# A change to a kernel

A Trainium2 kernel in Tile. Each change is traced through the code before it is run; then its result is given, and at the end why.

## The inputs

From the reference program:

~~~python
kernel_name = 'mk_recurrent_d2_jaxref_r8_4446d7'
~~~

The reference program's inputs, by name, type and shape:

~~~text
L0_attn_x: float32 [32, 256, 128]
L0_attn_Wq1: float32 [128, 128]
L0_attn_Wk1: float32 [128, 128]
L0_attn_Wq2: float32 [128, 128]
L0_attn_Wk2: float32 [128, 128]
L0_attn_Wv: float32 [128, 128]
L0_attn_Wout: float32 [128, 128]
L0_ffn_gate_w: float32 [128, 8]
L0_ffn_bias: float32 [8]
L0_ffn_up_w: float32 [8, 128, 512]
L0_ffn_up_b: float32 [8, 512]
L0_ffn_down_w: float32 [8, 512, 128]
L0_ffn_down_b: float32 [8, 128]
L0_ffn_sw_up: float32 [128, 512]
L0_ffn_sb_up: float32 [512]
L0_ffn_sw_down: float32 [512, 128]
L0_ffn_sb_down: float32 [128]
L1_attn_q_w: float32 [128, 128]
L1_attn_k_w: float32 [128, 128]
L1_attn_v_w: float32 [128, 128]
L1_attn_o_w: float32 [128, 128]
L1_attn_o_b: float32 [128]
L1_attn_unity_scale: float32 []
L1_ffn_wg: float32 [128, 8]
L1_ffn_w1: float32 [8, 128, 512]
L1_ffn_b1: float32 [8, 512]
L1_ffn_w2: float32 [8, 512, 128]
L1_ffn_b2: float32 [8, 128]
~~~

## The kernel

This version passes the check below. Parts that the changes do not touch are left out, as marked.

~~~python
from contextlib import ExitStack
from itertools import chain
from types import SimpleNamespace
import concourse.bass as bass
import concourse.tile as tile
from concourse import mybir
from concourse.bass_utils import run_bass_kernel_spmd
from concourse.masks import make_identity, make_upper_triangular
from concourse._compat import with_exitstack
F32 = mybir.dt.float32
BF16 = mybir.dt.bfloat16
I32 = mybir.dt.int32
AF = mybir.ActivationFunctionType
ALU = mybir.AluOpType
AX = mybir.AxisListType
PSUM = bass.MemoryType.PSUM
DRAM = bass.MemoryType.DRAM
P = 128
S = 256
NH = 16
D = 8
E = 8
NX = E + 1
FF = 512
NFC = FF // P
PT = 512
TT = PT // P
NK = 124
QB = 64
NQB = S // QB
WG = 20
EDGE = 8
EPS = 1e-5
OFF = 1e30
SKIP = 1e6
TB = 256
ROW = P + 1
NW = FF + NFC * P + NFC + P
def bc(ap, axis, n):
    ap = ap.unsqueeze(axis)
    shape = list(ap.shape)
    shape[axis] = n
    return ap.to_broadcast(shape)
def some(g, n):
    for _ in range(n):
        next(g, None)
@with_exitstack
def model_kernel(ctx: ExitStack, tc: tile.TileContext, a: dict, out: bass.AP):
    nc = tc.nc
    B = a["x"].shape[0]
    T = B * S
    NT = T // P
    NP = T // PT
    EARLY = max(1, 11 * NP // 16)
    CAP = 2 * ((T + E - 1) // E)
    MT = min(512, CAP)
    NS = MT // P
    xin = a["x"].rearrange("b s c -> (b s) c").rearrange("(n p) c -> p n c", p=P)
    outv = out.rearrange("b s c -> (b s) c").rearrange("(n p) c -> p n c", p=P)
    const = ctx.enter_context(tc.tile_pool(name="const", bufs=1))
    dram = ctx.enter_context(tc.tile_pool(name="scratch", bufs=1, space=DRAM))
    NB = 2 * T // TB + E
    disp0 = dram.tile([NB * TB, ROW], F32, name="disp0")
    moe0 = dram.tile([2 * T, P], F32, name="moe0")
    part = dram.tile([NP, P, 2, TT, P], F32, name="part")
    x1 = dram.tile([NP, P, TT, P], F32, name="x1")
    disp = dram.tile([E * CAP, ROW], F32, name="disp")
    moe = dram.tile([2 * T, P], F32, name="moe")
    ident = const.tile([P, P], F32, name="ident")
    make_identity(nc, ident)
    identb = const.tile([P, P], BF16, name="identb")
    nc.vector.tensor_copy(identb, ident)
    minus = const.tile([P, TT], F32, name="minus")
    nc.gpsimd.memset(minus, -0.5)
    riota = const.tile([P, E], F32, name="riota")
    nc.gpsimd.iota(riota, [[-1, E]], base=E, channel_multiplier=0,
                   allow_small_or_imprecise_dtypes=True)
    hmask = const.tile([P, 4], F32, name="hmask")
    nc.sync.dma_start(hmask, a["hmask"])
    FAR = 4 * T
    xr = const.tile([P, NT, ROW], F32, name="xr")
# ... lines 82 to 84 left out
    logit = const.tile([P, NT, E], F32, name="logit")
    tri = const.tile([P, P], F32, name="tri")
    make_upper_triangular(nc, tri, val=1.0, diag=True)
    stri = const.tile([P, P], F32, name="stri")
    make_upper_triangular(nc, stri, val=1.0, diag=False)
    ones = const.tile([P, P], F32, name="ones")
    nc.gpsimd.memset(ones, 1.0)
    gate = const.tile([P, 2, NT], F32, name="gate")
    sidx = const.tile([P, 2, NT], I32, name="sidx")
    wg1 = const.tile([P, E], F32, name="wg1")
    nc.sync.dma_start(wg1, a["wg1"])
    wqkvo = const.tile([P, 4, P], F32, name="wqkvo")
    ob = const.tile([P, P], F32, name="ob")
    keymask = const.tile([P, NQB // 2, 4, NK], BF16, name="keymask")
    qscale = const.tile([P, 1], F32, name="qscale")
    def layernorm(pool, src, dst, n):
        st = pool.tile([P, n, 6], F32, tag="lnst", name="lnst")
        mv = pool.tile([P, n, 2], F32, tag="lnmv", name="lnmv")
# ... lines 103 to 105 left out
        rs = pool.tile([P, n], F32, tag="lnrs", name="lnrs")
        nc.vector.tensor_scalar(rs, mv[:, :, 1], EPS, None, ALU.add)
        nc.gpsimd.tensor_tensor(rs, rs, minus[:, :n], ALU.pow)
        nb = pool.tile([P, n], F32, tag="lnnb", name="lnnb")
# ... lines 110 to 113 left out
    SYNC = mybir.DependencyInfo(mybir.DependencyClass.Sync, mybir.DependencyReason.DATA)
    paced, breaths = [], []
    breath = const.tile([P, 1], F32, name="breath")
    def pace(start):
        if paced and len(paced) % 3 == 0:
            breaths.append(nc.gpsimd.memset(breath, 0.0).ins)
            for ins in paced[-3:]:
                tc.add_manual_dep(breaths[-1], ins.name, SYNC, reason="three at a time")
        ins = start()
        if breaths:
            tc.add_manual_dep(ins.ins, breaths[-1].name, SYNC, reason="three at a time")
        paced.append(ins.ins)
        return ins
    class Scatter:
        def __init__(self, name, dst):
            self.name, self.dst, self.all = name, dst, []
        def put(self, idx, rows, bound, order=pace):
            ins = order(lambda: nc.gpsimd.indirect_dma_start(
                out=self.dst[:, :], out_offset=bass.IndirectOffsetOnAxis(ap=idx, axis=0),
                in_=rows, in_offset=None, bounds_check=bound - 1, oob_is_err=False))
            tc.declare_no_dep(ins.ins, group=self.name, reason="no two write the same slot")
            tc.add_to_no_dep_group(self.name, ins.ins)
            self.all.append(ins.ins)
        def behind(self, ins):
            for w in self.all:
                tc.add_manual_dep(ins.ins, w.name, SYNC, reason="reads what all of them wrote")
    def at_once(start):
        return start()
    def places(pool, xd):
        n = xd.shape[1]
        to = pool.tile([P, n], I32, tag="to", name="to", bufs=4)
        nc.gpsimd.tensor_scalar(to, xd[:, :, P], -1.0, float(FAR), ALU.mult, ALU.add)
        return to
    def top2(pool, lg, n):
        ri = bc(riota, 1, n)
        found = []
        cur = lg
        for k in range(2):
            m = pool.tile([P, n], F32, tag=f"tkm{k}", name=f"tkm{k}")
            nc.vector.tensor_reduce(m, cur, AX.X, ALU.max)
            eq = pool.tile([P, n, E], F32, tag="tkeq", name="tkeq")
            nc.vector.tensor_tensor(eq, cur, bc(m, 2, E), ALU.is_equal)
            nc.vector.tensor_tensor(eq, eq, ri, ALU.mult)
            r = pool.tile([P, n], F32, tag=f"tkr{k}", name=f"tkr{k}")
            nc.vector.tensor_reduce(r, eq, AX.X, ALU.max)
            oh = pool.tile([P, n, E], F32, tag=f"tkoh{k}", name=f"tkoh{k}")
            nc.vector.tensor_tensor(oh, ri, bc(r, 2, E), ALU.is_equal)
            found.append((m, r, oh))
            if k == 0:
                rest = pool.tile([P, n, E], F32, tag="tkrest", name="tkrest")
                nc.vector.scalar_tensor_tensor(rest, oh, -OFF, lg, ALU.mult, ALU.add)
                cur = rest
        return found
    def counted(rp, pool, tag, oh0, oh1):
        NK2 = 2 * NT
        ohs = rp.tile([P, E, 2, NT], F32, name=f"{tag}ohs")
        for k, oh in enumerate((oh0, oh1)):
            nc.vector.tensor_copy(ohs[:, :, k, :], oh.rearrange("p n e -> p e n"))
        ohf = ohs.rearrange("p e k n -> p e (k n)")
        yield
        pst = pool(f"{tag}tot")
        for e in range(E):
            nc.tensor.matmul(pst[:NK2, e : e + 1], lhsT=ohf[:, e, :], rhs=ones[:, 0:1],
                             start=True, stop=True)
        tot = rp.tile([P, E], F32, name=f"{tag}tot")
        nc.vector.tensor_copy(tot[:NK2], pst[:NK2, :E])
        totb = rp.tile([P, E, P], F32, name=f"{tag}totb")
        nc.vector.tensor_copy(totb[:NK2], bc(tot[:NK2], 2, P))
        yield
        pos = []
        for i in range(2):
            ps = pool(f"{tag}pos").rearrange("p (e n) -> p e n", n=P)
            for e in range(4):
                o = ps[:, e, :NK2]
                nc.tensor.matmul(o, lhsT=tri, rhs=ohf[:, 4 * i + e, :], start=True, stop=False)
                nc.tensor.matmul(o, lhsT=totb[:NK2, 4 * i + e, :], rhs=stri[:NK2, :NK2],
                                 start=False, stop=True)
            pos.append(ps)
        return ohf, tot, pos
    def read(back, rows, moe, p):
        for k in range(2):
            t0 = k * T + p * PT
            get = nc.sync.dma_start(rows[:, k], moe[t0 : t0 + PT, :].rearrange("(n p) c -> p n c", p=P))
            back.behind(get)
    recent = {}
    def note(made):
        recent[made.ins.engine] = made.ins
        return made
    ORDER = mybir.DependencyInfo(mybir.DependencyClass.NoSync, mybir.DependencyReason.DATA)
    def inline(made):
        if mybir.EngineType.PE in recent:
            tc.add_manual_dep(made.ins, recent[mybir.EngineType.PE].name, ORDER, reason="in the order given")
        return note(made)
    def queued(engines):
        e = ExitStack()
        for engine in engines:
            if engine in recent:
                e.enter_context(tc.issue_after(recent[engine]))
        return e
    PE, DVE, ACT = mybir.EngineType.PE, mybir.EngineType.DVE, mybir.EngineType.Activation
    def whole(g):
        while True:
            try:
                next(g)
            except StopIteration as end:
                return end.value
    ps_m = ctx.enter_context(tc.tile_pool(name="ps_m", bufs=3, space=PSUM))
    ps_y = ctx.enter_context(tc.tile_pool(name="ps_y", bufs=1, space=PSUM))
    def mm_tile(name):
        return ps_m.tile([P, 512], F32, tag="mm", name=name)
    class Attention:
        def __init__(self, c, dst):
            self.ak = c.enter_context(tc.tile_pool(name="ak", bufs=2, side="right"))
            self.one = c.enter_context(tc.tile_pool(name="ao", bufs=1, side="right"))
            self.pa = None
            self.dst = dst
            self.seqs = [(p, b) for p in range(NP) for b in range(2)]
            self.xTs, self.vas = [], []
            for n in range(2):
                xT = self.one.tile([P, S + 2 * EDGE], F32, name=f"axT{n}")
                nc.gpsimd.memset(xT[:, :EDGE], 0.0)
                nc.gpsimd.memset(xT[:, S + EDGE :], 0.0)
                self.xTs.append(xT)
                va = self.one.tile([P, NQB, NH, D + 1], F32, name=f"ava{n}")
                nc.gpsimd.memset(va[:, :, :, D : D + 1], 1.0)
                self.vas.append(va)
            self.steps = self.all()
        def pm(self, name):
            return mm_tile(name)
        def prepare(self, n):
            ak = self.ak
            p, b = self.seqs[n]
            t0 = p * TT + 2 * b
            pst = self.pm("apst")
            for i in range(2):
                nc.tensor.transpose(pst[:, i * P : (i + 1) * P], xn[:, t0 + i, :], ident)
            xT = self.xTs[n % 2]
            nc.scalar.copy(xT[:, EDGE : EDGE + S], pst[:, :S])
            strided = xT[:, EDGE : EDGE + S : 4]
            xw = ak.tile([P, NQB, NK - QB], F32, tag="axw", name="axw")
            nc.vector.tensor_copy(xw.rearrange("p i (n f) -> p i n f", f=3),
                                  bass.AP(xT.tensor, xT[:, 1:].offset,
                                          [xT[:, :].ap[0], [QB, NQB], [4, WG], [1, 3]]))
            yield
            psq = self.pm("apsq")
            nc.tensor.matmul(psq[:, :S], lhsT=wqkvo[:, 0, :], rhs=xT[:, EDGE : EDGE + S],
                             start=True, stop=True)
            qT = ak.tile([P, S], F32, tag="aqT", name="aqT")
            nc.scalar.activation(qT, psq[:, :S], AF.Copy, scale=qscale)
            yield
            psk = self.pm("apsk")[:, : NQB * NK].rearrange("p (i k) -> p i k", k=NK)
            nc.tensor.matmul(psk[:, :, :QB], lhsT=wqkvo[:, 1, :], rhs=bc(strided, 1, NQB),
                             start=True, stop=True)
            nc.tensor.matmul(psk[:, :, QB:], lhsT=wqkvo[:, 1, :], rhs=xw, start=True, stop=True)
            kb = ak.tile([P, NQB, 4, NK], F32, tag="akb", name="akb")
            for j in (0, 2):
                nc.scalar.activation(kb[:, :, j, :], psk, AF.Copy, scale=hmask[:, j : j + 1])
                nc.vector.tensor_scalar(kb[:, :, j + 1, :], psk, hmask[:, j + 1 : j + 2], None, ALU.mult)
            yield
            psv = self.pm("apsv")
            nc.tensor.matmul(psv[:QB, :P], lhsT=strided, rhs=wqkvo[:, 2, :], start=True, stop=True)
            for i in range(NQB):
                nc.tensor.matmul(psv[QB:NK, i * P : (i + 1) * P], lhsT=xw[:, i, :], rhs=wqkvo[:, 2, :],
                                 start=True, stop=True)
            va = self.vas[n % 2]
            nc.vector.tensor_copy(va[:QB, :, :, 0:D],
                                  bc(psv[:QB, :P].rearrange("k (h d) -> k h d", d=D), 1, NQB))
            nc.vector.tensor_copy(va[QB:NK, :, :, 0:D],
                                  psv[QB:NK].rearrange("k (i h d) -> k i h d", d=D, h=NH))
            yield
            self.ready = qT, kb, va
        def scores(self, qT, kb, st, pr):
            views = []
            for g in range(4):
                sc = self.pa.tile([P, 512], F32, tag="psc", name="apsc", bufs=4)[:, : 4 * NK]
                nc.tensor.matmul(sc, lhsT=identb, rhs=keymask[:, st].rearrange("p j k -> p (j k)"),
                                 start=True, stop=False)
                views.append(sc)
            for u in range(2):
                i = 2 * st + u
                for g in range(4):
                    r = slice(32 * g, 32 * g + 32)
                    nc.tensor.matmul(views[g][u * QB : (u + 1) * QB, :],
                                     lhsT=qT[r, i * QB : (i + 1) * QB],
                                     rhs=kb[r, i].rearrange("p j k -> p (j k)"),
                                     start=False, stop=True)
            for g in range(4):
                sv = views[g].rearrange("p (j k) -> p j k", j=4)
                to = pr[:, 4 * g : 4 * g + 4, :]
                mx = self.ak.tile([P, 4], F32, tag="amx", name="amx", bufs=4)
                nc.vector.tensor_reduce(mx, sv, AX.X, ALU.max)
                note(nc.vector.tensor_tensor(to, sv, bc(mx, 2, NK), ALU.subtract))
                note(nc.scalar.activation(to, to, AF.Exp))
        def turn(self, g, pr):
            psT = self.pm("apsT").rearrange("p (j q) -> p j q", j=4)
            for j in range(4):
                nc.tensor.transpose(psT[:NK, j, :], pr[:, 4 * g + j, :], ident)
            pT = self.ak.tile([P, 4, P], F32, tag="apT", name="apT", bufs=3)
            nc.scalar.copy(pT[:NK], psT[:NK])
            return pT
        def values(self, va, st, g, pT, avv):
            for j in range(4):
                h = 4 * g + j
                for u in range(2):
                    nc.tensor.matmul(avv[u * QB : (u + 1) * QB, h, :],
                                     lhsT=pT[:NK, j, u * QB : (u + 1) * QB],
                                     rhs=va[:NK, 2 * st + u, h, :], start=True, stop=True)
        def project(self, o, dst):
            pso = self.pm("apso")[:, :P]
            nc.tensor.transpose(pso, o, ident)
            oT = self.ak.tile([P, P], F32, tag="aoT", name="aoT")
            nc.scalar.copy(oT, pso)
            yield
            psf = self.pm("apsf")[:, :P]
            nc.tensor.matmul(psf, lhsT=oT, rhs=wqkvo[:, 3, :], start=True, stop=True)
            nc.vector.tensor_tensor(dst, psf, ob, ALU.add)
            yield
        def stack(self, front, back, st, ahead, owed):
            if back is None:
                if front is not None:
                    self.scores(*front)
                return iter(())
            va, sb, pr, dst = back
            av = ps_y.tile([P, 512], F32, tag="y", name="apav")
            avv = av[:, : NH * (D + 1)].rearrange("p (h d) -> p h d", d=D + 1)
            pT = {g: self.turn(g, pr) for g in range(2)}
            if front is not None:
                self.scores(*front)
            between = ((ahead,), (owed,), (ahead,), (owed,)) if st == 0 else                 ((ahead,), (), (owed,), (owed, ahead))
            for g in range(4):
                self.values(va, sb, g, pT.pop(g), avv)
                if g < 2:
                    pT[g + 2] = self.turn(g + 2, pr)
                for one in between[g]:
                    next(one, None)
            ak = self.ak
            rd = ak.tile([P, NH], F32, tag="ard", name="ard")
            nc.vector.reciprocal(rd, avv[:, :, D])
            o = ak.tile([P, P], F32, tag="ao", name="ao")
            nc.vector.tensor_tensor(o.rearrange("p (h d) -> p h d", d=D), avv[:, :, 0:D],
                                    bc(rd, 2, D), ALU.mult)
            return self.project(o, dst)
        def all(self):
            for _ in self.prepare(0):
                pass
            last = None
            owed, ahead = iter(()), iter(())
            for n, (p, b) in enumerate(self.seqs):
                for _ in ahead:
                    pass
                qT, kb, va = self.ready
                ahead = self.prepare(n + 1) if n + 1 < len(self.seqs) else iter(())
                dst = self.dst[p]
                for st in range(2):
                    pr = self.ak.tile([P, NH, NK], F32, tag="apr", name="apr")
                    owed = self.stack((qT, kb, st, pr), last, st, ahead, owed)
                    last = va, st, pr, dst[:, 2 * b + st, :]
                    yield
            for _ in range(2):
                owed = self.stack(None, last, 0, ahead, owed)
                last = None
                for _ in owed:
                    pass
    def route1():
        with ExitStack() as cr:
            rp = cr.enter_context(tc.tile_pool(name="rp", bufs=1))
            NK2 = 2 * NT
            (m0, r0, oh0), (_, r1, oh1) = top2(rp, logit, NT)
            rs = rp.tile([P, 2, NT], F32, name="rs")
            for k, r in enumerate((r0, r1)):
                nc.vector.tensor_copy(rs[:, k, :], r)
            ohf, _, pos = yield from counted(rp, mm_tile, "h", oh0, oh1)
            own = rp.tile([P, E, NK2], F32, name="own")
# ... lines 387 to 389 left out
            loc = rp.tile([P, 2, NT], F32, name="loc")
            locf = loc.rearrange("p k n -> p (k n)")
            nc.vector.tensor_reduce(locf, own.rearrange("p e n -> p n e"), AX.X, ALU.add)
            valid = rp.tile([P, 2, NT], F32, name="valid")
            nc.vector.tensor_scalar(valid, loc, float(CAP), None, ALU.is_le)
            slot = rp.tile([P, 2, NT], F32, name="slot")
# ... lines 396 to 398 left out
            drop = rp.tile([P, 2, NT], F32, name="drop")
# ... lines 400 to 402 left out
            ex = rp.tile([P, NT, E], F32, name="ex")
            nc.vector.tensor_tensor(ex, logit, bc(m0, 2, E), ALU.subtract)
            nc.scalar.activation(ex, ex, AF.Exp)
            z = rp.tile([P, NT], F32, name="z")
            nc.vector.tensor_reduce(z, ex, AX.X, ALU.add)
            nc.vector.reciprocal(z, z)
            nc.vector.tensor_tensor(ex, ex, bc(z, 2, E), ALU.mult)
            for k, oh in enumerate((oh0, oh1)):
                nc.vector.tensor_tensor(oh, oh, ex, ALU.mult)
                nc.vector.tensor_reduce(gate[:, k, :], oh, AX.X, ALU.add)
            nc.vector.tensor_tensor(z, gate[:, 0, :], gate[:, 1, :], ALU.add)
            nc.vector.reciprocal(z, z)
            nc.vector.tensor_scalar(z, z, 0.5, None, ALU.mult)
            nc.vector.tensor_tensor(gate, gate, bc(z, 1, 2), ALU.mult)
            nc.vector.tensor_tensor(gate, gate, valid, ALU.mult)
    out1 = Scatter("rows1", disp)
    back1 = Scatter("results1", moe)
    with ExitStack() as c0:
        w0 = c0.enter_context(tc.tile_pool(name="w0", bufs=1))
        wk = c0.enter_context(tc.tile_pool(name="wk0", bufs=2))
        c0a = c0.enter_context(ExitStack())
        wa = c0a.enter_context(tc.tile_pool(name="wa0", bufs=1, side="right"))
        ka = c0a.enter_context(tc.tile_pool(name="ka0", bufs=2, side="right"))
        ps_t = c0a.enter_context(tc.tile_pool(name="ps_t", bufs=2, space=PSUM))
        ps_p = c0a.enter_context(tc.tile_pool(name="ps_p", bufs=1, space=PSUM))
        wproj = wa.tile([P, 5, P], F32, name="wproj")
        wout = wa.tile([P, P], F32, name="wout")
        cs = wa.tile([P, 2, 2, D], F32, name="cs")
        gw = w0.tile([P, E], F32, name="gw")
        gb = w0.tile([P, E], F32, name="gb")
        upw = wa.tile([P, FF], F32, name="upw")
        dnw = wa.tile([P, NFC, P], F32, name="dnw")
        upb = wa.tile([P, NFC], F32, name="upb")
        dnb = wa.tile([P, P], F32, name="dnb")
        smask = wa.tile([P, NH // 2, 2, 32], F32, name="smask")
        dmask = wa.tile([P, P], F32, name="dmask")
        gate0 = w0.tile([P, 2, NT], F32, name="gate0")
        slot0 = w0.tile([P, 2, NT], I32, name="slot0")
        wrow = w0.tile([P, NB], I32, name="wrow")
# ... lines 442 to 444 left out
        def load(p):
            x = wk.tile([P, TT, P], F32, tag="x", name="x", bufs=6)
            nc.sync.dma_start(x, xin[:, p * TT : (p + 1) * TT, :])
            return x
        nc.scalar.dma_start(wproj, a["wproj"])
        nc.scalar.dma_start(cs, a["cs"])
        nc.scalar.dma_start(smask, a["smask"])
        nc.vector.tensor_scalar(dmask, tri, 1.0 / (D * D), None, ALU.mult)
        nc.scalar.dma_start(wout, a["wout"])
        nc.scalar.dma_start(upw, a["sw_up"])
# ... lines 455 to 459 left out
        for n in range(2):
            vz = wa.tile([P, 2, NH, 32], F32, name=f"vz{n}")
            nc.gpsimd.memset(vz, 0.0)
            vzs.append(vz)
        zero = w0.tile([P, 4 * ROW], F32, name="zero")
        nc.gpsimd.memset(zero, 0.0)
        def clear(rows, n):
            m = rows.shape[0] // n
            run = 4 * rows.shape[1]
            for i in range(n):
                nc.sync.dma_start(rows[i * m : (i + 1) * m, :].rearrange("(p r s) d -> p r (s d)", p=P, s=4),
                                  bc(zero[:, :run], 1, m // P // 4))
                yield
        def begin(p, x):
            t = slice(p * TT, (p + 1) * TT)
            layernorm(wk, x, xn[:, t, :], TT)
            pst = mm_tile("pst")
            for i in range(TT):
                nc.tensor.transpose(pst[:, i * P : (i + 1) * P], xn[:, p * TT + i, :], ident)
            xnT = wk.tile([P, PT], F32, tag="xnT", name="xnT")
# ... lines 480 to 482 left out
            for i in range(TT):
                nc.tensor.matmul(pg[:, i, :], lhsT=xnT[:, i * P : (i + 1) * P], rhs=gw,
                                 start=True, stop=True)
            nc.vector.tensor_tensor(logit[:, t, :], pg, bc(gb, 1, TT), ALU.add)
        def route0():
            with ExitStack() as cr:
                rp = cr.enter_context(tc.tile_pool(name="rp0", bufs=1))
# ... lines 490 to 493 left out
                NJ = T // TB
                starts = rp.tile([P, NJ], F32, name="starts")
                nc.gpsimd.iota(starts, [[TB, NJ]], base=0, channel_multiplier=0,
                               allow_small_or_imprecise_dtypes=True)
                more = rp.tile([P, E, NJ], F32, name="more")
                nc.vector.tensor_tensor(more, bc(psn[:, :E], 2, NJ), bc(starts, 1, E), ALU.is_gt)
                nb = rp.tile([P, E], F32, name="nb")
                nc.vector.tensor_reduce(nb, more, AX.X, ALU.add)
                ends = nb
                for d in (1, 2, 4):
                    e2 = rp.tile([P, E], F32, name=f"ends{d}")
# ... lines 505 to 507 left out
                base = rp.tile([P, E], F32, name="base")
                nc.vector.tensor_tensor(base, ends, nb, ALU.subtract)
                nc.vector.tensor_scalar(base, base, float(TB), -1.0, ALU.mult, ALU.add)
                own = rp.tile([P, E, 2 * NT], F32, name="own")
# ... lines 512 to 514 left out
                slot = rp.tile([P, 2 * NT], F32, name="slot")
                nc.vector.tensor_reduce(slot, own.rearrange("p e n -> p n e"), AX.X, ALU.add)
                nc.vector.tensor_copy(slot0.rearrange("p k n -> p (k n)"), slot)
                blk = rp.tile([P, NB], F32, name="blk")
                nc.gpsimd.iota(blk, [[1, NB]], base=0, channel_multiplier=0,
                               allow_small_or_imprecise_dtypes=True)
                row = rp.tile([P, 1], F32, name="row")
                nc.gpsimd.iota(row, [[0, 1]], base=0, channel_multiplier=1,
                               allow_small_or_imprecise_dtypes=True)
                ex0 = rp.tile([P, NB], F32, name="ex0")
# ... lines 525 to 529 left out
                sc = rp.tile([P, NT, E], F32, name="sc")
                nc.scalar.activation(sc, logit, AF.Sigmoid)
                for k, oh in enumerate((oh0, oh1)):
                    nc.vector.tensor_tensor(oh, oh, sc, ALU.mult)
                    nc.vector.tensor_reduce(gate0[:, k, :], oh, AX.X, ALU.add)
                den = rp.tile([P, NT], F32, name="den")
# ... lines 536 to 538 left out
                nc.vector.tensor_scalar(den, den, 0.1, None, ALU.mult)
                nc.vector.tensor_tensor(gate0, gate0, bc(den, 1, 2), ALU.mult)
        ce = c0.enter_context(ExitStack())
        out0 = Scatter("rows0", disp0)
        back0 = Scatter("results0", moe0)
        def dispatch():
            for k in range(2):
                if k:
                    nc.gpsimd.tensor_scalar(xr[:, :, P], xr[:, :, P], float(-T), None, ALU.add)
                for n in range(NT):
                    out0.put(slot0[:, k, n : n + 1], xr[:, n, :], NB * TB)
                    yield
        def prepare(b, seq):
            p, t0 = b // 2, 2 * b
            if b % 2 == 0:
                pst = mm_tile("pxt")
                for i in range(TT):
                    inline(nc.tensor.transpose(pst[:, i * P : (i + 1) * P], xn[:, t0 + i, :], ident))
                xT = ka.tile([P, PT], F32, tag="xT", name="xT")
                nc.scalar.copy(xT, pst)
                xTs[p] = xT
            xT = xTs[p]
            yield
            psv = mm_tile("psv")
            cols = [slice((b % 2) * S + c * P, (b % 2) * S + (c + 1) * P) for c in range(2)]
            for c in range(2):
                inline(nc.tensor.matmul(psv[:, c * P : (c + 1) * P], lhsT=xT[:, cols[c]], rhs=wproj[:, 4, :],
                                 start=True, stop=True))
            v = ka.tile([P, P], F32, tag="v", name="v")
            nc.scalar.copy(v, psv[:, :P])
            pv = psv[:, : 2 * P].rearrange("p (i g j d) -> p i g j d", i=2, g=4, j=4)
            vz = vzs[b % 2]
            vv = vz.rearrange("p i (g j) (k d) -> p i g j k d", g=4, k=4)
            for j in range(4):
                nc.scalar.copy(vv[:, :, :, j, j, :], pv[:, :, :, j, :])
            seq.vz, seq.feat = vz, []
            yield
            for c in range(2):
                psp = mm_tile("psp")
                inline(nc.tensor.matmul(psp, lhsT=xT[:, cols[c]],
                                 rhs=wproj[:, 0:4, :].rearrange("p t c -> p (t c)"),
                                 start=True, stop=True))
                tu = ka.tile([P, 2, 4 * P], F32, tag="tu", name="tu")
                for u in range(2):
                    nc.vector.tensor_tensor(tu[:, u].rearrange("p (g d) -> p g d", d=D),
                                            psp.rearrange("p (g d) -> p g d", d=D),
                                            bc(cs[:, u, c, :], 1, 4 * NH), ALU.mult)
                yield
                r = ka.tile([P, 4, NH, D], F32, tag="rot", name="rot")
                rv = r.rearrange("p t h (u d) -> p (t h) u d", u=2)
                tv = tu.rearrange("p n (g u d) -> p n g u d", u=2, d=D // 2)
                for u in range(2):
                    nc.vector.tensor_tensor(rv[:, :, u, :], tv[:, 0, :, u, :], tv[:, 1, :, 1 - u, :],
                                            ALU.add)
                f = ka.tile([P, 2, NH * D * D], F32, tag="feat", name="feat", bufs=3)
                for n, eng in ((1, makers[1]), (0, makers[0])):
                    eng.tensor_tensor(f[:, n].rearrange("p (h i j) -> p h i j", i=D, j=D),
                                      bc(r[:, n], 3, D), bc(r[:, 2 + n], 2, D), ALU.mult)
                seq.feat.append(f)
                yield
            pss = mm_tile("pss").rearrange("p (m w c) -> p m w c", w=2, c=32)
            v4 = v.rearrange("p (w g c) -> p g w c", w=2, g=2)
            for m in range(NH // 2):
                inline(nc.tensor.matmul(pss[:, m], lhsT=seq.feat[0][:, 1, m * P : (m + 1) * P],
                                 rhs=v4[:, m // 4], start=True, stop=True))
            seq.state = ka.tile([P, NH // 2, 2, 32], F32, tag="state", name="state")
            nc.vector.tensor_tensor(seq.state, pss, smask, ALU.mult)
            yield
        def turn(seq, m):
            pst = ps_t.tile([P, 512], F32, tag="t", name="ptr").rearrange("p (n c) -> p n c", n=4)
            for n in range(2):
                for c in range(2):
                    inline(nc.tensor.transpose(pst[:, 2 * n + c], seq.feat[c][:, n, m * P : (m + 1) * P], ident))
            qk = ka.tile([P, 4, P], F32, tag="qk", name="qk", bufs=4)
            note(nc.scalar.copy(qk, pst))
            return qk
        pp = ps_p.tile([P, 2, 2, 2, P], F32, name="pp")
        turns = [0]
        def pattern(qk):
            pat = ka.tile([P, 2, 2, P], F32, tag="pat", name="pat", bufs=4)
            psp = pp[:, :, turns[0] % 2]
            turns[0] += 1
            for c in range(2):
                for w in range(2):
                    r = slice(64 * w, 64 * w + 64)
                    inline(nc.tensor.matmul(psp[:, w, c], lhsT=qk[r, 2 + c], rhs=qk[r, c],
                                            start=True, stop=True))
            note(nc.vector.tensor_tensor(pat, psp, bc(bc(dmask, 1, 2), 1, 2), ALU.mult))
            return pat
        def earlier(y, seq, ms, done):
            first = ms[0] == 0
            for w in range(2):
                for m in ms:
                    g = 2 * w + m // 4
                    inline(nc.tensor.matmul(y[32 * g : 32 * g + 32, P:S], lhsT=seq.state[64 * w : 64 * w + 64, m, w],
                                     rhs=done[m][0][64 * w : 64 * w + 64, 1], start=first, stop=False))
        def values(y, seq, ms, done):
            last = ms[1] == NH // 2 - 1
            for c in range(2):
                for w in range(2):
                    for m in ms:
                        g = 2 * w + m // 4
                        inline(nc.tensor.matmul(y[32 * g : 32 * g + 32, c * P : (c + 1) * P],
                                         lhsT=seq.vz[:, c, m + 8 * w, :], rhs=done[m][1][:, w, c],
                                         start=False, stop=last and c == 1))
        def shared(p, so):
            hs = ka.tile([P, NFC, PT], F32, tag="hs", name="hs")
            for f in range(NFC):
                psu = mm_tile("psu")
                inline(nc.tensor.matmul(psu, lhsT=upw[:, f * P : (f + 1) * P], rhs=xTs[p],
                                 start=True, stop=True))
                nc.scalar.activation(hs[:, f, :], psu, AF.Gelu, bias=upb[:, f : f + 1])
                yield
            dn = mm_tile("dn").rearrange("p (i c) -> p i c", i=TT)
            for i in range(TT):
                for f in range(NFC):
                    inline(nc.tensor.matmul(dn[:, i, :], lhsT=hs[:, f, i * P : (i + 1) * P],
                                     rhs=dnw[:, f, :], start=(f == 0), stop=(f == NFC - 1)))
            nc.vector.scalar_tensor_tensor(so[:, 1], dn, 0.1, bc(dnb, 1, TT), ALU.mult, ALU.add)
            yield
        def outward(b, y):
            p = b // 2
            yT = ka.tile([P, S], F32, tag="yT", name="yT")
            nc.scalar.copy(yT, y)
            yield
            pso = mm_tile("pso")
            for i in range(2):
                inline(nc.tensor.matmul(pso[:, i * P : (i + 1) * P], lhsT=yT[:, i * P : (i + 1) * P],
                                 rhs=wout, start=True, stop=True))
            nc.scalar.copy(sos[p][:, 0, 2 * (b % 2) : 2 * (b % 2) + 2, :],
                           pso[:, : 2 * P].rearrange("p (i c) -> p i c", i=2))
            if b % 2:
                nc.scalar.dma_start(part[p], sos[p])
            yield
        def attention0():
            order = ((0, 4), (1, 5), (2, 6), (3, 7))
            seqs = [SimpleNamespace() for _ in range(B)]
            for _ in prepare(0, seqs[0]):
                pass
            ahead = [turn(seqs[0], m) for m in order[0]]
            owed = None
            tail = iter(())
            for b in range(B):
                seq = seqs[b]
                nxt = prepare(b + 1, seqs[b + 1]) if b + 1 < B else iter(())
                y = None
                for n, ms in enumerate(order):
                    done = {m: (qk, pattern(qk)) for m, qk in zip(ms, ahead)}
                    if owed:
                        owed[0]()
                    if n < 3:
                        ahead = [turn(seq, m) for m in order[n + 1]]
                    elif b + 1 < B:
                        for _ in nxt:
                            pass
                        ahead = [turn(seqs[b + 1], m) for m in order[0]]
                    next(nxt, None)
                    yield
                    if owed:
                        owed[1]()
                    next(nxt, None)
                    next(tail, None)
                    if n == 0:
                        y = ps_y.tile([P, 512], F32, tag="y", name="y")[:, :S]
                    def before(y=y, seq=seq, ms=ms, done=done):
                        earlier(y, seq, ms, done)
                    def within(y=y, seq=seq, ms=ms, done=done, b=b, end=(n == 3)):
                        nonlocal tail
                        values(y, seq, ms, done)
                        if end:
                            tail = outward(b, y)
                            next(tail)
                    owed = before, within
                    yield
            for pay in owed:
                pay()
            for _ in tail:
                pass
        def fetch(i):
            wt = ek.tile([P, NW], F32, tag="wt", name="wt", bufs=3)
            nc.gpsimd.indirect_dma_start(
                out=wt, out_offset=None, in_=a["wexp"][:, :],
                in_offset=bass.IndirectOffsetOnAxis(ap=wrow[:, i : i + 1], axis=0),
            )
            xd = ek.tile([P, TB // P, ROW], F32, tag="xd", name="xd", bufs=4)
            get = nc.sync.dma_start(xd, disp0[i * TB : (i + 1) * TB, :].rearrange("(p s) d -> p s d", p=P))
            out0.behind(get)
            return wt, xd
        def experts():
            got = {i: fetch(i) for i in range(2)}
            last = None
            for i in range(NB + 1):
                if i < NB:
                    if i + 2 < NB:
                        got[i + 2] = fetch(i + 2)
                    wt, xd = got.pop(i)
                    pst = mm_tile("xdt")
                    with queued([PE] if i == 0 else []):
                        for s in range(TB // P):
                            nc.tensor.transpose(pst[:, s * P : (s + 1) * P], xd[:, s, :P], ident)
                    xdT = ek.tile([P, TB], F32, tag="xdT", name="xdT")
                    nc.vector.tensor_copy(xdT, pst[:, :TB])
                    yield
                    ha = ek.tile([P, NFC, TB], F32, tag="ha", name="ha", bufs=3)
# ... lines 743 to 753 left out
                if last is not None:
# ... lines 755 to 762 left out
                    od = ek.tile([P, TB // P, P], F32, tag="od", name="od")
                    nc.vector.tensor_tensor(od, psd, bc(wl[:, NW - P : NW], 1, TB // P), ALU.add)
                    for s in range(TB // P):
                        back0.put(tl[:, s : s + 1], od[:, s, :], 2 * T, order=at_once)
                    yield
                if i < NB:
                    last = (wt, ha, xd)
        def combine0(p):
            t = slice(p * TT, (p + 1) * TT)
            x = load(p)
            so = bk.tile([P, 2, TT, P], F32, tag="soin", name="soin")
            nc.sync.dma_start(so, part[p])
            rows = bk.tile([P, 2, TT, P], F32, tag="rows", name="rows")
            read(back0, rows, moe0, p)
            yield
            acc = so[:, 1]
            for k in range(2):
                nc.gpsimd.tensor_tensor(rows[:, k], rows[:, k], bc(gate0[:, k, t], 2, P), ALU.mult)
            yield
            for k in range(2):
                nc.vector.tensor_tensor(acc, acc, rows[:, k], ALU.add)
            mx = wk.tile([P, TT], F32, tag="mx", name="mx")
            nc.vector.tensor_reduce(mx, acc, AX.X, ALU.max, apply_absolute_value=True)
# ... lines 786 to 788 left out
            for i in range(TT):
                nc.scalar.activation(acc[:, i, :], acc[:, i, :], AF.Copy, scale=mx[:, i : i + 1])
            th = rows[:, 0]
            nc.scalar.activation(th, acc, AF.Tanh)
            nc.gpsimd.tensor_tensor(so[:, 0], so[:, 0], acc, ALU.mult)
# ... lines 794 to 803 left out
            xnT1 = wk.tile([P, PT], F32, tag="xnT1", name="xnT1")
# ... lines 805 to 818 left out
        def step():
            nonlocal at, sh
            p, n = at // 16, at % 16
            if n == 0:
                sos[p] = ka.tile([P, 2, TT, P], F32, tag="so", name="so")
# ... lines 824 to 831 left out
        SPP = 16
        BLOCK = 4
        x = [load(p) for p in range(min(5, NP))]
        wipe = clear(disp0, 9)
        for p in range(NP):
            if p + 5 < NP:
                x.append(load(p + 5))
            begin(p, x[p])
            if p >= 4:
# ... lines 841 to 853 left out
        wipe = chain(clear(disp, 8), clear(moe, 8))
        for n, _ in enumerate(dispatch()):
            if n % 5 != 4:
                step()
            if n % 8 == 0:
                some(wipe, 1)
        ek = ce.enter_context(tc.tile_pool(name="ek0", bufs=2))
        for n, _ in enumerate(experts()):
            if n % BLOCK == 0:
                step()
        ce.close()
        bk = c0.enter_context(tc.tile_pool(name="bk0", bufs=4))
        EVERY, LATER = 4, (0, 3, 4, 5, 6, 8, 9)
        LAYER1 = 3
        t0 = at
        plan = sorted((t0 + EVERY * p + d, p, n) for p in range(NP) for n, d in enumerate(LATER))
        going = {}
        now = t0
        begun = 0
        def results(now):
            while plan and plan[0][0] < now and plan[0][1] <= (now - 4) // SPP - 1:
                _, p, n = plan.pop(0)
                if n == 0:
                    going[p] = combine0(p)
                next(going[p])
# ... lines 879 to 885 left out
        late = ctx.enter_context(tc.tile_pool(name="sres", bufs=1, side="right"))
        sres = late.tile([P, EARLY * TT, P], F32, name="sres")
        att = Attention(ctx, {p: sres[:, p * TT : (p + 1) * TT, :] for p in range(EARLY)})
        cs1 = ExitStack()
        att.pa = cs1.enter_context(tc.tile_pool(name="ps_s", bufs=4, space=PSUM))
        with tc.manual_schedule(engines={mybir.EngineType.PE}):
            while plan:
                next(att.steps)
# ... lines 894 to 897 left out
    def dispatch1(m):
        for k, n in todo[:m]:
            if (k, n) == (0, 0):
                nc.gpsimd.tensor_scalar(xr[:, :, P], xr[:, :, P], float(T), None, ALU.add)
            out1.put(sidx[:, k, n : n + 1], xr[:, n, :], E * CAP)
        del todo[:m]
    with tc.manual_schedule(engines={mybir.EngineType.PE}):
        for _ in route1():
            next(att.steps)
            next(att.steps)
            begun += 2
    res = ctx.enter_context(tc.tile_pool(name="res1", bufs=1))
    w1 = res.tile([P, E, FF], F32, name="w1")
    w2 = res.tile([P, E, NFC, P], F32, name="w2")
    b1 = res.tile([P, E, NFC], F32, name="b1")
    b2 = res.tile([P, E, P], F32, name="b2")
    nc.sync.dma_start(b1, a["b1"])
    nc.sync.dma_start(b2, a["b2"].partition_broadcast(P))
    for e in range(E):
        nc.sync.dma_start(w1[:, e, :], a["w1"][:, e, :])
        nc.sync.dma_start(w2[:, e], a["w2"][:, e])
    with tc.manual_schedule(engines={mybir.EngineType.PE}):
        while todo:
            dispatch1(4)
# ... lines 922 to 924 left out
    with ExitStack() as cm:
        mk = cm.enter_context(tc.tile_pool(name="mk", bufs=2))
        pm = cm.enter_context(tc.tile_pool(name="pm", bufs=2, space=PSUM))
        def up(e, row):
            xd = mk.tile([P, NS, ROW], F32, tag="xd", name="xd", bufs=4)
            get = nc.sync.dma_start(xd, disp[row : row + MT, :].rearrange("(p s) d -> p s d", p=P))
            out1.behind(get)
            pst = pm.tile([P, 512], F32, tag="mt", name="mpst")
            for s in range(NS):
                nc.tensor.transpose(pst[:, s * P : (s + 1) * P], xd[:, s, :P], ident)
            xdT = mk.tile([P, MT], F32, tag="xdT", name="xdT")
            nc.vector.tensor_copy(xdT, pst[:, :MT])
            yield
            hd = mk.tile([P, NFC, MT], F32, tag="hd", name="hd")
# ... lines 939 to 948 left out
        def down(e, hd, xd):
            to = places(mk, xd)
            psd = pm.tile([P, 4, P], F32, tag="md", name="mpsd")
            for s in range(NS):
                for f in range(NFC):
                    nc.tensor.matmul(psd[:, s, :], lhsT=hd[:, f, s * P : (s + 1) * P],
                                     rhs=w2[:, e, f, :], start=(f == 0), stop=(f == NFC - 1))
            od = mk.tile([P, NS, P], F32, tag="od", name="od", bufs=3)
            nc.vector.tensor_tensor(od, psd[:, :NS, :], bc(b2[:, e, :], 1, NS), ALU.add)
            for s in range(NS):
                back1.put(to[:, s : s + 1], od[:, s, :], 2 * T, order=at_once)
        rows = [(e, e * CAP + q * MT) for e in range(E) for q in range(CAP // MT)]
        ups = [up(*r) for r in rows]
        next(ups[0])
        last = None
        for n, r in enumerate(rows):
            hd, xd = next(ups[n])
            if n + 1 < len(rows):
                next(ups[n + 1])
            if last is not None:
# ... lines 969 to 971 left out
    with ExitStack() as cb:
        bk = cb.enter_context(tc.tile_pool(name="bk", bufs=3))
        def combine(p):
            rows = bk.tile([P, 2, TT, P], F32, tag="rows", name="rows")
            read(back1, rows, moe, p)
            x = bk.tile([P, TT, P], F32, tag="xc", name="xc")
            nc.sync.dma_start(x, x1[p])
            yield
            y = bk.tile([P, TT, P], F32, tag="yc", name="yc")
            t = slice(p * TT, (p + 1) * TT)
            for k in range(2):
                nc.gpsimd.tensor_tensor(rows[:, k], rows[:, k], bc(gate[:, k, t], 2, P), ALU.mult)
            nc.vector.tensor_tensor(y, rows[:, 0], rows[:, 1], ALU.add)
            th = rows[:, 0]
            nc.scalar.activation(th, y, AF.Tanh)
            yield
# ... lines 988 to 993 left out
        att.pa = cb.enter_context(tc.tile_pool(name="ps_r", bufs=4, space=PSUM))
# ... lines 995 to 999 left out
        def parts(now):
            while plan and plan[0][0] <= now:
                _, p = plan.pop(0)
                if p not in going:
                    going[p] = combine(p)
                with queued([DVE, ACT]):
                    next(going[p])
        with tc.manual_schedule(engines={mybir.EngineType.PE}):
            for t in range(begun, 4 * NP):
                if t % 4 == 0 and t // 4 not in att.dst:
                    att.dst[t // 4] = bk.tile([P, TT, P], F32, tag="s1", name="s1")
# ... lines 1011 to 1015 left out
def _layout(i):
    import ml_dtypes
    import numpy as np
    def own(v):
        return np.ascontiguousarray(v)
    f32 = np.float32
    L0, L1 = "L0_attn_", "L1_attn_"
# ... lines 1023 to 1025 left out
    proj = [np.asarray(i[L0 + n])[turned].T for n in ("Wq1", "Wk1", "Wq2", "Wk2")]
    proj.append(np.asarray(i[L0 + "Wv"]).T)
    inv = (f32(1) / f32(10000.0) ** (np.arange(0, D, 2, dtype=f32) / f32(D))).astype(f32)
    angle = np.arange(S, dtype=f32)[:, None] * inv[None, :]
# ... lines 1030 to 1054 left out
    ], 2).reshape(E * P, NW)
    return {
        "x": own(i[L0 + "x"]),
        "wproj": own(np.stack(proj, 1)),
# ... lines 1059 to 1079 left out
def kernel(**inputs):
    import concourse.bacc as bacc
    nc = bacc.Bacc("TRN2", target_bir_lowering=False, num_devices=1)
    arrays, aps = {}, {}
    for name, v in _layout(inputs).items():
        arrays[f"in_{name}"] = v
        aps[name] = nc.dram_tensor(f"in_{name}", v.shape, mybir.dt.from_np(v.dtype), kind="ExternalInput").ap()
    out = nc.dram_tensor("out_x", arrays["in_x"].shape, F32, kind="ExternalOutput").ap()
    with tile.TileContext(nc) as tc:
        model_kernel(tc, aps, out)
    r = run_bass_kernel_spmd(nc, [arrays], core_ids=[0])
    return r.results[0]["out_x"]
~~~

## The check

Each version is built for the chip and then run in the instruction-level simulator with its race detector on. The run must end, and the outputs must be finite and agree with the reference within bounds. A version can fail by a data race, a semaphore race, a deadlock, NaN or inf, wrong values, a read of memory that it has not written, or a refusal by the build. The simulator fills memory that was never written with NaN and refuses most reads of bytes that still belong to an earlier tile. Tile gives a tile its slot at its first write; tiles of one tag take their slots in the order in which the code first writes them, while other ready work may be reordered; a deadlock over slots is found when the kernel is built. The race detector takes semaphore waits and drains, with what follows from them, as order. Queue order serves between TensorE's matmuls and transposes, except in the row-tile case below; on another engine it does not order a compute instruction's write after an earlier compute instruction's read, whatever the distance. It also counts as data races, when nothing orders them, two engines on one PSUM bank and 32-partition quadrant, reads included; two matmuls from different row tiles of one tiling mode into one bank and quadrant; and two Pool instructions in which different Q7 cores both read or both write the same 16 partitions, the cores being counted from each operand's start partition. A wait on an engine's compute instruction covers its earlier compute instructions. Most reads of SBUF or PSUM bytes last written under another tensor's name are refused, padding included.

## Change 1, to the kernel above

~~~diff
--- before.py
+++ after.py
@@ -201,8 +201,8 @@
         return made
     ORDER = mybir.DependencyInfo(mybir.DependencyClass.NoSync, mybir.DependencyReason.DATA)
     def inline(made):
-        if mybir.EngineType.PE in recent:
-            tc.add_manual_dep(made.ins, recent[mybir.EngineType.PE].name, ORDER, reason="in the order given")
+        if made.ins.engine in recent:
+            tc.add_manual_dep(made.ins, recent[made.ins.engine].name, ORDER, reason="in the order given")
         return note(made)
     def queued(engines):
         e = ExitStack()
@@ -616,14 +616,21 @@
         turns = [0]
         def pattern(qk):
             pat = ka.tile([P, 2, 2, P], F32, tag="pat", name="pat", bufs=4)
-            psp = pp[:, :, turns[0] % 2]
+            turn = turns[0] % 2
+            psp = pp[:, :, turn]
             turns[0] += 1
+            made = []
             for c in range(2):
                 for w in range(2):
                     r = slice(64 * w, 64 * w + 64)
-                    inline(nc.tensor.matmul(psp[:, w, c], lhsT=qk[r, 2 + c], rhs=qk[r, c],
-                                            start=True, stop=True))
-            note(nc.vector.tensor_tensor(pat, psp, bc(bc(dmask, 1, 2), 1, 2), ALU.mult))
+                    made.append((turn, nc.tensor.matmul(psp[:, w, c], lhsT=qk[r, 2 + c], rhs=qk[r, c],
+                                                        start=True, stop=True)))
+            made.append((1 - turn, nc.vector.tensor_tensor(pat, psp, bc(bc(dmask, 1, 2), 1, 2), ALU.mult)))
+            for n, one in made:
+                group = f"pattern{n}"
+                tc.declare_no_dep(one.ins, group=group, reason="the halves' rows lie by turns")
+                tc.add_to_no_dep_group(group, one.ins)
+                inline(one)
             return pat
         def earlier(y, seq, ms, done):
             first = ms[0] == 0
~~~

### Trace

1. The diff, hunk by hunk.
   - `inline`: the test `mybir.EngineType.PE in recent` becomes `made.ins.engine in recent`, and the dependency goes to the latest noted instruction of the maker's own engine. It is a NoSync edge and touches no buffer.
   - `pattern`: the parity of `turns[0]` is kept in a local `turn`. The four matmuls into `pp[:, :, turn]` are tagged `turn`, and the VectorE multiply that reads the same half is tagged `1 - turn`. Each is declared free of dependencies within group `pattern0` or `pattern1`, then passed through `inline`. Shapes, pool tags, `pat` (bufs=4) and `qk` (bufs=4) are unchanged. The PSUM tile is `pp`.

2. `inline` first. Does the wider test alter the TensorE calls? For a matmul or transpose, `made.ins.engine` is PE, so the same edge to the same latest PE instruction is made. The only printed `inline` call on another engine is the new one on the multiply. Its edge goes to `recent[DVE]`, which earlier `pattern` calls set through `note`. Could this edge close a cycle? Multiply k+1 follows multiply k on DVE, and multiply k needs only its own matmuls, `dmask` and a `pat` slot. The `pat` tiles are also first written in that order. The edge runs with the code order, so no cycle forms. Being NoSync between two DVE instructions, it says nothing about PE.

3. Names. The local `turn` in `pattern` hides the function `turn(seq, m)`. Does `pattern` call that function? Its body uses `turn` only as an index and a tag, while the calls `turn(seqs[0], m)` stand in `attention0`, a separate scope. The hidden name is harmless.

4. The declaration calls. `Scatter.put` makes the same pair, `tc.declare_no_dep(ins.ins, group=..., reason=...)` then `tc.add_to_no_dep_group(...)`, after the instruction has been created. The new calls have the same form, so the arguments are legal, and members of one group get no direct wait on one another for a tensor they share.

5. The groups, by hand. Write M(k) for the four matmuls of call k and V(k) for its multiply.
   - k=0: turn 0. M(0) is in `pattern0`, V(0) in `pattern1`.
   - k=1: turn 1. M(1) is in `pattern1`, V(1) in `pattern0`.
   - k=2: turn 0. M(2) is in `pattern0`, V(2) in `pattern1`.
   - k=3: turn 1. M(3) is in `pattern1`, V(3) in `pattern0`.

   Is the read-after-write V(0) on M(0) lost? They are in different groups, so it stays. Is the write-after-read M(2) on V(0), over the same half, lost? `pattern0` against `pattern1`, so it stays. The data itself therefore remains protected. The pairs that lose their edge are M(1) with V(0), M(2) with V(1), M(3) with V(2), and so on to the last call: always the next turn's matmuls against the multiply still reading the previous turn. V with V and M with M in one group are on one engine each.

6. Where do the two halves lie? `pp = ps_p.tile([P, 2, 2, 2, P], F32, name="pp")` has per-partition dims (w, turn, c, column). One step of w is 2·2·128 = 512 fp32 = 2048 bytes, exactly one bank. One step of `turn` is 2·128 = 256 fp32 = 1024 bytes, half a bank. So `pp[:, :, 0]` is columns 0–255 of both banks, and `pp[:, :, 1]` is columns 256–511 of the same two banks. The reason text, "the halves' rows lie by turns", does not describe separate banks. Nor do the halves differ in partitions: each matmul writes 128 partitions (`qk[r, 2 + c]` has 128 columns), and V reads all 128. All four quadrants of both banks are shared by the two turns.

7. Do the row tiles collide as well? M with w=0 uses rows 0–63 and writes bank w=0; w=1 uses rows 64–127 and writes bank w=1. Each bank sees one row tile from `pattern`, whichever turn it is, so that rule holds. `start=True` for the second turn clears has_written bits over the bank, but each product is a single matmul with `start=True, stop=True`, so nothing accumulates across halves. Values are not at risk from the bits.

8. Does anything else order M(1) after V(0)? In `attention0`, `done = {m: (qk, pattern(qk)) for m, qk in zip(ms, ahead)}` calls `pattern` twice in succession, for example for m=0 and m=4. M(1) follows M(0) on PE through `inline`. Its inputs are the second `qk`, written by `nc.scalar.copy(qk, pst)` on ACT, and that copy depends on transposes in `ps_t`. None of these waits on V(0). `pat` is read by `values`, issued later through `owed[1]()`, so the wait of PE on V(0) comes only after M(1). The slots of `pat` are a wait for DVE, not for PE. V(0) itself waits for all of M(0), whose last matmul is immediately before M(1) on PE. So V(0) becomes ready as M(1) starts, and no semaphore stands between them.

9. What does that mean for the memory? The Trainium skill's page "PSUM — Partial Sum Buffer" says that a TensorE write and a VectorE access on one bank and 32-partition quadrant at the same time raise a collision, disjoint columns of the bank included; guarding must be by bank and quadrant, not by address. Before the change Tile's same-bank serialization of two engines within one tensor supplied the missing edge, and the group removes it. The check counts two engines on one bank and quadrant without order as a data race.

10. Middle and last trips. For M(2) against V(1), between them come `owed[0]()`, the next turns and `owed[1]()`. From the second step on, `values` waits on earlier `pat` tiles, which may cover V(k) for some pairs across steps. Within each step, though, the pair of successive `pattern` calls repeats the picture of step 8, through the last sequence. The race thus recurs at every even k.

11. Weighing. The `inline` edge, the shadowed name, the declaration form, the row tiles and the data dependencies close. The unordered M(k+1) against V(k) on the same two banks and all quadrants does not, and it arises at the first two `pattern` calls on any schedule. Finite values would still be right in the simulator, since the columns differ, so the forecast is a report of a data race on a PSUM bank from the first pair of `pattern` calls.

Verdict before the run: it fails with a data race (chance of passing: 4 in 100).

### Result

The version failed with a data race.

~~~text
PsumBankConflict: PSUM bank conflict (core 0): DVE READ(pp_159) and the earlier PE WRITE(pp_159) both use PSUM bank 6, partitions 0-31, and nothing orders them: the earlier instruction is PE instruction #47 and engine DVE is only synchronized with PE instructions through #44.
Prior Instruction I-311 :  PE Matmult out=[dt.float32@pp_159_set+384:[[1024, 128], [1, 128]]] in=[dt.float32@qk_300_set+128:[[512, 64], [1, 128]], dt.float32@qk_300_set+384:[[512, 64], [1, 128]]] start_tensor_calc=True stop_tensor_calc=True tile_size=(64, 128) tile_position=(0, 0) 
Current Instruction I-307 : DVE TensorTensor wait:S[PE_49]>=44 out=[dt.float32@pat_302_set:[[512, 128], [1, 512]]] in=[dt.float32@pp_159_set:[[1024, 128], [512, 2], [1, 256]], dt.float32@dmask_137_set:[[128, 128], [0, 2], [0, 2], [1, 128]]] op=AluOpType.mult  update:S[DVE_49]++1
~~~

## Trying a fix

Steps 6, 8 and 9 found this: I-311, PE #47, is a second-turn matmul at `pp` element 384; I-307 waits only through #44. The group dropped the same-bank edge. Overlap must be between banks, so each `w` bank needs its own multiply and Tile's kept edges.

~~~diff
--- before.py
+++ after.py
@@ -617,19 +617,12 @@
         def pattern(qk):
             pat = ka.tile([P, 2, 2, P], F32, tag="pat", name="pat", bufs=4)
-            turn = turns[0] % 2
-            psp = pp[:, :, turn]
+            psp = pp[:, :, turns[0] % 2]
             turns[0] += 1
-            made = []
-            for c in range(2):
-                for w in range(2):
-                    r = slice(64 * w, 64 * w + 64)
-                    made.append((turn, nc.tensor.matmul(psp[:, w, c], lhsT=qk[r, 2 + c], rhs=qk[r, c],
-                                                        start=True, stop=True)))
-            made.append((1 - turn, nc.vector.tensor_tensor(pat, psp, bc(bc(dmask, 1, 2), 1, 2), ALU.mult)))
-            for n, one in made:
-                group = f"pattern{n}"
-                tc.declare_no_dep(one.ins, group=group, reason="the halves' rows lie by turns")
-                tc.add_to_no_dep_group(group, one.ins)
-                inline(one)
+            for w in range(2):
+                r = slice(64 * w, 64 * w + 64)
+                for c in range(2):
+                    inline(nc.tensor.matmul(psp[:, w, c], lhsT=qk[r, 2 + c], rhs=qk[r, c],
+                                            start=True, stop=True))
+                inline(nc.vector.tensor_tensor(pat[:, w], psp[:, w], bc(dmask, 1, 2), ALU.mult))
             return pat
         def earlier(y, seq, ms, done):
~~~

Each multiply now reads one bank, and without the groups Tile orders it against both turns' matmuls there. Matmuls of the other `w` may still run beside it, in the other bank, and each bank keeps one row tile. The two multiplies fill both halves of `pat`, ordered by `inline`. PSUM and SBUF totals stay. The remaining risk is scheduling, from more VectorE instructions and the new matmul order; it looks small. Chance of passing: 90 in 100.

The patched version passed the check.

The run confirms that the race is gone with one multiply per bank; the patched version was not run on a chip. The patch cures the fault: Tile's same-bank edges are back. It gives up the next turn's matmuls beside a multiply on their own bank and keeps only overlap across banks. The own multiply for each `w` bank serves the overlap across banks and is not needed to remove the race: the kernel before the change passed with one multiply over both banks. The new matmul order and the split were not tested apart.

## Why change 1 failed

The deciding rule is the check's: two engines on one PSUM bank and 32-partition quadrant with no order between them are a data race, reads included. Before the change no declaration stood here, and Tile ordered the two engines within `pp` by bank, though the halves lay in the same places.

On a chip. The Trainium skill's PSUM page states the same hazard, disjoint columns included: a chip may raise `PSUM_COLLISION` and read wrong data, so it could be harmed too where the two accesses overlap (not run).

The trace in hindsight. Steps 5, 6 and 8 decided it: the crossed group tags, the shared banks and the missing wait. Step 5's list with "always" is too narrow: V(1) and M(0), both in `pattern0`, lose their edge as well, but V(1) waits for M(1), which follows M(0) on PE.

Step 10 is false in "between them come `owed[0]()`, the next turns and `owed[1]()`": for M(2) against V(1) `owed` is still None, so neither of its two calls runs. It is also false in "which may cover V(k) for some pairs across steps" as far as `values` goes. Between two steps `owed[1]()` reads the preceding step's `pat` tiles, not those just made. Its "at every even k" is thus no proven limit; odd k may race too (not run).

The failing run settles the first even pair only. The patched version's pass shows that ordering each bank against its own multiply is enough for the check.

To carry over. When a change declares accesses to parts of one PSUM tile independent, compute each part's byte offset against the 2 KiB bank and its partitions. Disjoint columns of one bank still need order between any two engines that touch the same 32-partition quadrant of it, reads included.
